# A change to a kernel

A Trainium2 kernel in raw Bass. Each change is traced through the code before it is run; then its result is given, and at the end why.

## The inputs

From the reference program:

~~~python
kernel_name = 'mk_macaron_d1_jaxref_r8_033e99'
~~~

The reference program's inputs, by name, type and shape:

~~~text
L0_attn_x: float32 [4, 1024, 128]
L0_attn_norm1_w: float32 [128]
L0_attn_in_proj_w: float32 [548, 128]
L0_attn_conv_w: float32 [288, 4]
L0_attn_conv_b: float32 [288]
L0_attn_A_log: float32 [4, 16]
L0_attn_dt_bias: float32 [4]
L0_attn_D: float32 [4]
L0_attn_out_proj_w: float32 [128, 256]
L0_attn_norm2_w: float32 [128]
L0_attn_gate_w: float32 [352, 128]
L0_attn_up_w: float32 [352, 128]
L0_attn_down_w: float32 [128, 352]
L0_ffn_sw1: float32 [128, 256]
L0_ffn_sw2: float32 [128, 256]
L0_ffn_sw3: float32 [256, 128]
L0_ffn_ew1: float32 [8, 128, 256]
L0_ffn_ew2: float32 [8, 128, 256]
L0_ffn_ew3: float32 [8, 256, 128]
L0_ffn_rw: float32 [128, 8]
L0_ffn_rb: float32 [8]
~~~

## The kernel

This version passes the check below. Parts that the changes do not touch are left out, as marked.

~~~python
import numpy as np
import concourse.bass as bass
from concourse import mybir
from contextlib import ExitStack
F32 = mybir.dt.float32
F32R = mybir.dt.float32r
U32 = mybir.dt.uint32
I16 = mybir.dt.int16
BF16 = mybir.dt.bfloat16
ALU = mybir.AluOpType
ACT = mybir.ActivationFunctionType
P = 128
TOK = 4096
BT = 512
NB = TOK // BT
TT = BT // P
HID = 256
NE = 8
NT = 2 * TOK // P + NE
NPAIR = NT // 2
STRIDE = TOK + P
DUMMY = NE * STRIDE
# ... lines 23 to 28 stand in the diff
SEQ = TOK // NSEQ
SQ = SEQ // BT
DI = 256
NH = 4
DH = DI // NH
DS = 16
TAPS = 4
CH = 32
CT = P // CH
CB = BT // CH
FF = 352
FC = 3
RMS_EPS = 1e-6
IN_COLS = 2 * DI + 2 * DS + NH
ROUND = 1.5 * 2 ** 23
# ... lines 44 to 48 left out
class Steps:
    def __init__(self, eng, sem, per, turn):
        self.eng, self.sem, self.per, self.turn, self.k = eng, sem, per, turn, 0
    def step(self, instruction):
        self.k += 1
        instruction.then_inc(self.sem, 1)
    def settle(self):
        self.eng.wait_ge(self.sem, self.turn * self.per + self.k)
    def close(self):
        assert self.k == self.per, (self.k, self.per)
# ... lines 59 to 61 left out
    def step(self, instruction):
        self.k += 1
        instruction.then_inc(self.sem, 1)
    def settle(self):
        self.eng.wait_ge(self.sem, self.k)
def macaron(nc, A, out):
    ctx = ExitStack()
    with ctx:
        def sb(name, shape, dt=F32):
            return ctx.enter_context(nc.sbuf_tensor(name, shape, dt))
# ... lines 72 to 75 left out
        xs = nc.dram_tensor("xs", [DUMMY + P, ROW], F32, kind="Internal").ap()
# ... lines 77 to 95 left out
        past = part(0, [P, NT, NE])
        skipped = part(0, [P, NT, NE])
# ... lines 98 to 109 left out
        tile_iota = sb("tile_iota", [P, NT])
        tile_row = sb("tile_row", [P, NT])
# ... lines 112 to 140 left out
        tile_e = sb("tile_e", [P, NT])
        tile_w = sb("tile_w", [P, NT], U32)
        row_f = sb("row_f", [P, NT])
        row_at = sb("row_at", [P, NT], U32)
        dest = sb("dest", [P, NT], U32)
# ... lines 146 to 168 left out
        zt = part(1, [P, TAPS - 1 + BT])
        zn = part(1, [P, TT, P])
        us = sb("us", [P, 2, 2, BT])[:, :, :, :]
        zs = sb("zs", [P, 2, 2, BT])[:, :, :, :]
        t_all = part(1, [P, 6, BT])
        t0, t1, t2, t3, t4, t5 = (t_all[:, n, :] for n in range(6))
        taps_in = us.rearrange("p a b c -> p (a b c)")[:, 0:TAPS * (DI + 2 * DS)]
        columns_in = zs.rearrange("p a b c -> p (a b c)")[:, 0:IN_COLS]
        cfs = part(1, [P, 2, BT])
        bf = sb("bf", [P, TT, CT * P])[:, :, :]
        cfx = sb("cfx", [P, TT, CT * NH * CH])[:, :, :]
        decay = sb("decay", [P, 2, TT, CT * CT + CT + 2])
        amv = sb("amv", [P, 2, TT, 2])
        arstd = sb("arstd", [P, 2, TT])
        phase = sb("phase", [P, 2, CB + 1])
        bc_act = part(1, [P, BT])[0:2 * DS, :]
# ... lines 185 to 190 stand in the diff
        bc_sq = sb("bc_sq", [P, 2 * TT, DS])
        bc_n = sb("bc_n", [P, 3, 2 * TT])
        ctot = sb("ctot", [P, TT, CT])
        cmid = sb("cmid", [P, TT, CT])
        cinc = sb("cinc", [P, TT, CT])
        refs = sb("refs", [P, TT, CT])
        turns = sb("turns", [P, 3, CB])
        phase_c = sb("phase_c", [P, CB])
        phase_b = sb("phase_b", [P, CB])
        state = sb("state", [P, 2, DI])
        state_new = sb("state_new", [P, DI])
        tm = sb("tm", [P, 2, DI + P])
        gram = sb("gram", [P, 2, CT, NH, CH])
        hnt = part(1, [P, BT])
        hb = part(1, [P, TT, P])
# ... lines 206 to 208 left out
        hsm = sb("hsm", [P, 3, TT])
# ... lines 210 to 278 left out
        (amv_ready, arstd_ready, zn_ready, zt_ps_ready, zt_ready, uz_ps_ready, bc_ps_ready, dt_ps_ready, silu_u_done, silu_bc_done, silu_z_done, bct_ps_ready,
# ... lines 280 to 283 left out
         mix_ps_ready, hmv_ready, hr_ready, hn_ready, hnt_ps_ready, hnt_ready,
         gate_ps_ready, up_ps_ready, silu_g_done, hf_ready, ffn_ps_ready, mixer_done,
         oy_ready, chunk_logs_ready, hb_ready, state_clear, own_act, own_dve_pre, own_dve_front, own_dve_back, own_dve_tail, own_pool_pre,
         own_pool_tail, own_pool_refs) = (sem("m_" + n) for n in (
            "amv", "arstd", "zn", "zt_ps", "zt", "uz_ps", "bc_ps", "dt_ps", "silu_u", "silu_bc", "silu_z", "bct_ps", "bc_n2", "bc_norm", "bcn",
# ... lines 289 to 292 left out
            "oy", "chunk_logs", "hb", "state_clear", "own_act", "own_dve_pre", "own_dve_front", "own_dve_back", "own_dve_tail",
            "own_pool_pre", "own_pool_tail", "own_pool_refs"))
        def after(eng, semaphore, value):
            if not (isinstance(value, int) and value <= 0):
                eng.wait_ge(semaphore, value)
# ... lines 298 to 319 left out
        def table(engine, tensor, at, n, top_value):
            return nc.values_load_multi_w_load_instructions(
                tensor[0:1, at:at + n], engines=[engine], min_val=0, max_val=top_value,
                skip_runtime_bounds_check_because="computed on the chip from counts that the shapes bound")[1]
        block = ctx.enter_context(nc.Block())
        @block.sync
        def _(sp):
# ... lines 327 to 347 left out
            sp.dma_start(col[:, :], A["columns"]).then_inc(col_in, 16)
            sp.dma_start(w_z[:, :], A["in_proj_t"][:, 0:DI]).then_inc(wm_in, 16)
            sp.dma_start(w_out[:, :, :], A["out_proj_t"].rearrange("(k p) d -> p k d", p=P)).then_inc(wm_in, 16)
            sp.dma_start(w_gate[:, :], A["gate_t"]).then_inc(wm_in, 16)
            sp.dma_start(w_up[:, :], A["up_t"]).then_inc(wm_in, 16)
            sp.dma_start(w_down[:, 0:2, :], A["down_t"][0:2 * P].rearrange("(k p) d -> p k d", p=P)).then_inc(wm_in, 16)
            sp.dma_start(w_down[0:FF - 2 * P, 2, :], A["down_t"][2 * P:FF]).then_inc(wm_in, 16)
            sp.wait_ge(route_const, ROUTE_CONST)
            sp.dma_start(xs[DUMMY:DUMMY + P, :], fill[:, :]).then_inc(fill_stored, 16)
            sp.wait_ge(fill_stored, 16)
            yv = ys.rearrange("(t p k) d -> p t (k d)", p=P, k=2)
            ov = out.rearrange("b (t p) d -> p (b t) d", p=P)
            for call in range(2):
                sp.wait_ge(pads_ready, call + 1)
                pads = table(mybir.EngineType.SP, pad_row, 0, NE, DUMMY - P)
# ... lines 363 to 374 stand in the diff
                    sp.dma_start(x_tiles[:, i % XIN, :], xs[bass.ds(at[i], P), :]).then_inc(tile_in[i % XIN], 16)
                for r in range(YRING):
                    sp.wait_ge(y_stored[r], 32 * (NPAIR // YRING) * (call + 1))
                ring = BACK[call]
                for n in range(NB):
                    if n >= ring:
                        sp.wait_ge(combined, call * NB + n - ring + 1)
                    sp.dma_start(y_in[call][:, n % ring, :, :], yv[:, n * TT:(n + 1) * TT, :]).then_inc(block_in[n], 16)
            for n in range(NB):
                sp.wait_ge(combined, NB + n + 1)
                sp.dma_start(ov[:, n * TT:(n + 1) * TT, :], x[:, n * TT:(n + 1) * TT, :]).then_inc(out_stored, 16)
            sp.wait_ge(out_stored, 16 * NB)
        def pool_mixer_const(pool):
            m = mixer_const
            pool.memset(restart[:, :, :], 1.0).then_inc(m, 1)
# ... lines 390 to 399 left out
            pool.tensor_scalar(pow_in[:, 2:3], col[:, C_ALOG:C_ALOG + 1], -0.5, None, ALU.mult).then_inc(m, 1)
            pool.wait_ge(m, 11)
            pool.memset(restart[:, :, 0:1], 0.0).then_inc(m, 1)
            pool.memset(restart_small[:, :, 0:1], 0.0).then_inc(m, 1)
            pool.affine_select(out=causal[:, :, :, :], in_=causal[:, :, :, :], compare_op=ALU.is_ge, fill=0.0, base=0,
                               pattern=[[CH, CT], [0, NH], [1, CH]], channel_multiplier=-1).then_inc(m, 1)
            pool.affine_select(out=own_head[:, :], in_=own_head[:, :], compare_op=ALU.is_ge, fill=0.0, base=0,
                               pattern=[[-CH, NH], [0, DH]], channel_multiplier=1).then_inc(m, 1)
            pool.tensor_tensor(root_a[:, :], pow_in[:, 0:1], pow_in[:, 1:2], ALU.pow).then_inc(m, 1)
            pool.tensor_tensor(root_a_inv[:, :], pow_in[:, 0:1], pow_in[:, 2:3], ALU.pow).then_inc(m, 1)
            pool.wait_ge(m, 17)
            pool.affine_select(out=own_head[:, :], in_=own_head[:, :], compare_op=ALU.is_ge, fill=0.0, base=CH - 1,
                               pattern=[[CH, NH], [0, DH]], channel_multiplier=-1).then_inc(m, 1)
        def pool_clear_features(pool):
            pool.memset(bf, 0.0).then_inc(features_clear, 1)
# ... lines 415 to 421 stand in the diff
            var = amv[:, q, :, 1]
            pool.wait_ge(amv_ready, n + 1)
            apart(pool)
            step(pool.tensor_scalar(asmall[:, 0, :], var, LN_EPS, None, ALU.add))
            step(pool.tensor_tensor(arstd[:, q, :], asmall[:, 0, :], minus_half[:, 0, :], ALU.pow))
            step(pool.tensor_tensor(asmall[:, 1, :], arstd[:, q, :], arstd[:, q, :], ALU.mult))
            step(pool.tensor_tensor(asmall[:, 2, :], asmall[:, 1, :], var, ALU.mult))
# ... lines 429 to 435 stand in the diff
                n = SQ * b + q
                pool.wait_ge(bc_n2_ready, n + 1)
                pool.tensor_tensor(bc_n[:, 1, :], bc_n[:, 0, :], half8[:, :], ALU.pow).then_inc(bc_norm_ready, 1)
            def c_places(b, q):
                n = SQ * b + q
                pool.wait_ge(features_clear, 2)
                pool.wait_ge(cf_ready, n + 1)
                apart(pool)
                for h in range(NH):
                    rows = slice(h * CH, (h + 1) * CH)
                    pool.tensor_scalar(cfx[rows].rearrange("p t (j h c) -> p t j h c", j=CT, h=NH)[:, :, :, h, :],
                                       t4[rows].rearrange("p (t j c) -> p t j c", t=TT, j=CT),
                                       1.0, 0.0, ALU.mult, ALU.add).then_inc(cfx_ready, 1)
                pool.wait_ge(cfx_ready, NH * n + NH)
            def log_refs(b, q):
                n = SQ * b + q
                own = Steps(pool, own_pool_refs, 3, n)
                pool.wait_ge(chunk_logs_ready, n + 1)
                own.step(pool.tensor_tensor(refs[:, :, :], cinc[:, :, :], ctot[:, :, :], ALU.subtract))
# ... lines 455 to 458 left out
                for j in range(CT):
                    pool.tensor_tensor(d[:, :, j * CT:(j + 1) * CT],
                                       refs[:, :, j:j + 1].broadcast_to([P, TT, CT]), refs[:, :, :], ALU.subtract)
                own.step(pool.tensor_tensor(d[:, :, CT * CT + CT + 1:], cinc[:, :, CT - 1:CT], refs[:, :, CT - 1:CT],
                                            ALU.subtract))
# ... lines 464 to 470 left out
            def tail(b, q):
                n = SQ * b + q
                own = Steps(pool, own_pool_tail, 3, n)
                def step(instruction):
                    own.step(instruction)
                    own.settle()
                pool.wait_ge(hmv_ready, n + 1)
                step(pool.tensor_tensor(hsm[:, 0, :], hmv[:, :, 0], hmv[:, :, 0], ALU.mult))
                step(pool.tensor_tensor(hsm[:, 1, :], hsm[:, 0, :], hmv[:, :, 1], ALU.add))
                apart(pool)
                step(pool.tensor_scalar(hsm[:, 0, :], hsm[:, 1, :], RMS_EPS, None, ALU.add))
                pool.tensor_tensor(hsm[:, 2, :], hsm[:, 0, :], minus_half[:, 0, :], ALU.pow).then_inc(hr_ready, 1)
                own.close()
            def body(now, next, then):
                if then:
                    pool_norms(pool, *then)
# ... lines 487 to 494 left out
        def pool_route_const(pool):
# ... lines 496 to 503 left out
            pool.iota(tile_iota[:, :], pattern=[[1, NT]], base=0, channel_multiplier=0,
                      allow_small_or_imprecise_dtypes=True).then_inc(route_const, 1)
            pool.iota(tile_row[:, :], pattern=[[P, NT]], base=0, channel_multiplier=0,
# ... lines 507 to 515 left out
        def pool_rstd(pool, own, turn, blocks=1):
            at = slice(turn % NB, turn % NB + blocks)
            pool.wait_ge(mv_ready, turn + blocks)
            own.step(pool.tensor_scalar(var_eps[:, at, :], mv[:, at, :, 1], LN_EPS, None, ALU.add))
            own.settle()
            pool.tensor_tensor(rstd[:, at, :], var_eps[:, at, :], minus_half[:, 0:blocks, :], ALU.pow).then_inc(rstd_ready, blocks)
# ... lines 522 to 555 left out
        @block.gpsimd
        def _(pool):
            own = Own(pool, own_pool)
            pool.memset(ident[:, :], 0.0).then_inc(ident_ready, 1)
            pool.memset(minus_half[:, :, :], -0.5).then_inc(ident_ready, 1)
            pool.wait_ge(ident_ready, 2)
            pool.affine_select(out=ident[:, :], in_=ident[:, :], compare_op=ALU.not_equal, fill=1.0, base=0,
                               pattern=[[-1, P]], channel_multiplier=1).then_inc(ident_ready, 1)
            pool_ffn(pool, own, 0)
            pool_mixer(pool)
            pool_ffn(pool, own, 1)
        def act_mixer_const(act):
            act.wait_ge(conv_in, 32)
            act.activation(w_dt.rearrange("p (h c) -> p h c", h=NH),
                           columns_in[:, IN_COLS - NH:].rearrange("p (h a) -> p h a", a=1).broadcast_to([P, NH, 2 * DS]),
# ... lines 571 to 576 stand in the diff
            def zt_copy(b, q):
                n = SQ * b + q
                act.wait_ge(zt_ps_ready, n + 1)
                after(act, dt_ps_ready, n)
                halo = halo_zero[:, :] if q == 0 else zt[:, BT:]
                own = Steps(act, zt_ready, 2, n)
                own.step(act.activation(zt[:, 0:TAPS - 1], halo, ACT.Copy))
                own.settle()
                own.step(act.activation(zt[:, TAPS - 1:], pf_uz[1], ACT.Copy, scale=col[:, C_NORM1:C_NORM1 + 1]))
            def silu_u(b, q, k):
                n = SQ * b + q
                act.wait_ge(uz_ps_ready, 4 * n + k + 1)
                if k == 0:
                    after(act, y_ready, 2 * (n - 1))
                act.activation(us[:, q, k, :], uz_bank(b, q, 0, k), ACT.Silu,
                               bias=col[:, C_CONVB + k:C_CONVB + k + 1]).then_inc(silu_u_done, 1)
            def silu_bc(b, q):
                n = SQ * b + q
                act.wait_ge(bc_ps_ready, n + 1)
                act.activation(bc_act, pf_uz[0][0:2 * DS], ACT.Silu,
                               bias=col[0:2 * DS, C_CONVBC:C_CONVBC + 1]).then_inc(silu_bc_done, 1)
            def silu_z(b, q, k):
                n = SQ * b + q
                act.wait_ge(uz_ps_ready, 4 * n + k + 3)
                if k == 0:
                    after(act, mix_ps_ready, n - 1)
                act.activation(zs[:, q, k, :], uz_bank(b, q, 1, k), ACT.Silu).then_inc(silu_z_done, 1)
            def dt_parts(b, q):
                n = SQ * b + q
                owns[0] = Steps(act, own_act, 4, n)
                act.wait_ge(dt_ps_ready, n + 1)
                after(act, bf_ready, n)
                act.activation(t1, pf_uz[1], ACT.Relu, bias=col[:, C_DTB:C_DTB + 1])
                owns[0].step(act.activation(t0, pf_uz[1], ACT.Abs, bias=col[:, C_DTB:C_DTB + 1]))
            def softplus(b, q):
                owns[0].settle()
                step(act.activation(t0, t0, ACT.Exp, scale=-1.0))
                act.activation(t0, t0, ACT.Ln, bias=1.0).then_inc(softplus_parts, 1)
            def theta(b, q):
                n = SQ * b + q
                act.wait_ge(dt_ready, n + 1)
                step(act.activation(t0, t1, ACT.Square, scale=root_a[:, :]))
                act.activation(t2, t1, ACT.Copy, scale=root_a[:, :])
                act.activation(t3, t0, ACT.Ln, bias=1.0).then_inc(theta_ready, 1)
            def inverse(b, q):
# ... lines 622 to 624 left out
                act.activation(t4, t4, ACT.Exp, scale=-0.5).then_inc(inv_ready, 1)
                owns[0].close()
            def decays(b, q):
                n = SQ * b + q
                act.wait_ge(decay_args_ready, n + 1)
                act.activation(decay[:, q, :, :], decay[:, q, :, :], ACT.Exp, scale=-0.5).then_inc(decays_ready, 1)
                act.wait_ge(decay_big_ready, n + 1)
                act.activation(cfs[:, q, :], cfs[:, q, :], ACT.Exp, scale=-0.5).then_inc(decays_ready, 1)
                act.activation(t3, t3, ACT.Exp, scale=0.5).then_inc(decays_ready, 1)
# ... lines 634 to 637 left out
            def to_turns(b, q):
                n = SQ * b + q
                act.wait_ge(angle_ready, n + 1)
                act.activation(t2, t2, ACT.Abs, scale=float(1 / (2 * np.pi))).then_inc(turns_ready, 1)
            def sine_c(b, q):
                n = SQ * b + q
                act.wait_ge(phase_c_ready, n + 1)
                act.activation(t4, t4, ACT.Sin, scale=TWO_PI).then_inc(sine_c_done, 1)
            def sine_b(b, q):
                n = SQ * b + q
                act.wait_ge(phase_b_ready, n + 1)
                act.activation(t0, t0, ACT.Sin, scale=TWO_PI).then_inc(sine_b_done, 1)
            def tm_copy(b, q, k):
                act.wait_ge(tm_ps_ready, TT * (SQ * b + q) + k + 1)
                act.activation(tm[:, k % 2, :], pb_t[:, 0:DI + P], ACT.Copy).then_inc(tm_ready, 1)
            def hnt_copy(b, q):
                n = SQ * b + q
                act.wait_ge(hnt_ps_ready, n + 1)
                act.activation(hnt, pb_t, ACT.Copy, scale=col[:, C_NORM2:C_NORM2 + 1]).then_inc(hnt_ready, 1)
            def silu_gate(b, q, c):
                n = SQ * b + q
                rows = slice(0, min(P, FF - c * P))
                act.wait_ge(gate_ps_ready, FC * n + c + 1)
                act.activation(hf[rows, c, :], pb_gate[c][rows], ACT.Silu).then_inc(silu_g_done, 1)
            def body(now, next, then):
                if now and next:
                    dt_parts(*next)
                if now:
                    tm_copy(*now, 1)
                if now and next:
                    softplus(*next)
                if now:
                    tm_copy(*now, 2)
                if now and next:
                    theta(*next)
# ... lines 673 to 678 stand in the diff
                    arctan(*next)
                if then:
                    silu_u(*then, 0)
                if next:
                    to_turns(*next)
                if then:
                    silu_u(*then, 1)
                    silu_z(*then, 0)
                    silu_z(*then, 1)
# ... lines 688 to 693 stand in the diff
                    sine_c(*next)
                    sine_b(*next)
                if now:
                    silu_gate(*now, 1)
                if then:
                    silu_bc(*then)
                if now:
# ... lines 701 to 707 stand in the diff
                softplus(*n)
                theta(*n)
                silu_u(*n, 0)
                silu_u(*n, 1)
                silu_z(*n, 0)
                silu_z(*n, 1)
            in_order(act, enter, body)
        def act_w_hi(act, e):
            act.wait_ge(experts_in[e // 4], 32)
            act.activation(up_hi[:, e, :], w_raw[:, e, :], ACT.Copy).then_inc(w_hi_ready, 1)
        def act_xt(act, turn):
            act.wait_ge(xt_ps_ready, turn + 1)
            if turn >= 2:
                act.wait_ge(b_ps_ready, 2 * (turn - 1))
            act.activation(xt[:, turn % 2, :], ps_t, ACT.Copy).then_inc(xt_ready, 1)
# ... lines 723 to 728 left out
        def act_tanh(act, call):
            act.wait_ge(gap_ready, NB * (call + 1))
            act.activation(gap_tanh[:, :], gap[:, :], ACT.Tanh, scale=0.5).then_inc(tanh_ready, 1)
        def act_split(act, call, p):
# ... lines 733 to 736 left out
            act.activation(xt_hi[:, p % 2, :], ps_tr[:, p % 2, 0:2 * P], ACT.Copy).then_inc(hi_ready, 1)
# ... lines 738 to 744 left out
        def act_hid_t(act, call, p):
# ... lines 746 to 749 left out
            act.activation(hid_t[:, p % 2, :], ps_d, ACT.Copy).then_inc(ht_ready, 1)
# ... lines 751 to 773 left out
        def _(act):
            act.wait_ge(shared_in, 48)
            act.activation(w_shared_down[:, :, :], w_shared_down[:, :, :], ACT.Copy, scale=0.5).then_inc(shared_down_ready, 1)
# ... lines 777 to 781 left out
            dve.wait_ge(conv_in, 32)
            for k in range(TAPS):
                r = dve.tensor_tensor(w_tap[:, k, :], taps_in.rearrange("p (k c) -> p k c", k=TAPS)[:, k, :],
                                      columns_in[:, DI:2 * DI + 2 * DS], ALU.mult)
            r.then_inc(mixer_const_dve, 1)
        def x_tile(b, q, t):
            return x[:, bass.ds(b * SQ * TT + q * TT + t, 1), :]
        def dve_mixer_stats(dve, b, q):
            n = SQ * b + q
            own = Steps(dve, own_dve_pre, 1, n)
            for t in range(TT):
                r = dve.bn_stats(astats[:, t, :], x_tile(b, q, t))
            own.step(r)
            own.settle()
            apart(dve)
# ... lines 797 to 811 stand in the diff
                owns[0].step(instruction)
                owns[0].settle()
            def chunks(t):
                return t.rearrange("p (c n) -> p c n", c=CB)
            def tile_chunks(t):
                return t.rearrange("p (t j c) -> p t j c", t=TT, j=CT)
            def flat(small):
                return small[:, :, :].rearrange("p t j -> p (t j)")
            def spread(small):
                return small.rearrange("p (c a) -> p c a", a=1).broadcast_to([P, CB, CH])
            def x_block(b, q):
                return x[:, bass.ds(b * SQ * TT + q * TT, TT), :]
            def bc_squares(b, q):
                n = SQ * b + q
                owns[0] = Steps(dve, own_dve_front, DVE_FRONT, n)
# ... lines 827 to 830 left out
            def bc_normed(b, q):
                n = SQ * b + q
                dve.wait_ge(bc_norm_ready, n + 1)
                after(dve, rep_ps_ready, n)
# ... lines 835 to 844 left out
            def theta_max(b, q):
                n = SQ * b + q
                dve.wait_ge(theta_ready, n + 1)
                after(dve, cfx_ready, NH * n)
                dve.tensor_scalar(t4, t0, 1.0, None, ALU.max).then_inc(theta_max_ready, 1)
                dve.tensor_scalar(t0, t0, 1.0, float(-np.pi / 2), ALU.is_gt, ALU.mult)
            def log_sums(b, q):
# ... lines 852 to 854 left out
                after(dve, decay_args_ready, n)
# ... lines 856 to 859 left out
                step(dve.tensor_tensor(chunks(t5), chunks(t5), spread(flat(cmid)), ALU.subtract))
                step(dve.tensor_tensor(t3, t5, t3, ALU.subtract))
# ... lines 862 to 869 left out
            def phase_sums(b, q):
# ... lines 871 to 876 left out
                step(dve.tensor_tensor(turns[:, 2, :], turns[:, 0, :], turns[:, 1, :], ALU.subtract))
# ... lines 878 to 885 left out
            def sine_args_c(b, q):
# ... lines 887 to 889 left out
                step(dve.tensor_tensor(t0, t0, t2, ALU.subtract))
                dve.tensor_tensor(t4, t4, t5, ALU.subtract).then_inc(phase_c_ready, 1)
            def sine_args_b(b, q):
                step(dve.tensor_tensor(chunks(t0), chunks(t0), spread(phase_b[:, :]), ALU.add))
                step(dve.tensor_scalar(t5, t0, ROUND, -ROUND, ALU.add, ALU.add))
                dve.tensor_tensor(t0, t0, t5, ALU.subtract).then_inc(phase_b_ready, 1)
# ... lines 896 to 907 left out
            def b_diagonal(b, q):
                dve.wait_ge(features_clear, 1)
                slot = bf
                diagonal = bass.AP(slot.tensor, slot.offset, [slot.ap[0], [CT * P, TT], [P + CH, CT], [1, CH]])
                step(dve.tensor_tensor(diagonal, tile_chunks(t0), tile_chunks(t3), ALU.mult))
            def b_between(b, q):
                slot = bf
                diagonal = bass.AP(slot.tensor, slot.offset, [slot.ap[0], [CT * P, TT], [P + CH, CT], [1, CH]])
                for j in range(1, CT):
                    between = decay[:, q, :, j * CT:j * CT + j].rearrange("p t (i a) -> p t i a", a=1)
                    r = dve.tensor_tensor(slot[:, :, j * P:j * P + j * CH].rearrange("p t (i c) -> p t i c", i=j),
                                          diagonal[:, :, 0:j, :], between.broadcast_to([P, TT, j, CH]), ALU.mult)
                r.then_inc(bf_ready, 1)
            def c_relative(b, q):
                n = SQ * b + q
                dve.wait_ge(cf_ready, n + 1)
                to_chunk = decay[:, q, :, CT * CT:CT * CT + CT].rearrange("p t (j a) -> p t j a", a=1)
                dve.tensor_tensor(tile_chunks(cfs[:, q, :]), tile_chunks(t4), to_chunk.broadcast_to([P, TT, CT, CH]),
# ... lines 926 to 938 stand in the diff
                    dve.memset(state[:, 0, :], 0.0).then_inc(state_clear, 1)
            def gram_copy(b, q, k):
                dve.wait_ge(gram_ps_ready, TT * (SQ * b + q) + k + 1)
                apart(dve)
                dve.copy_predicated(gram[:, k % 2].rearrange("p j h c -> p (j h c)"),
                                    causal[:, :, :, :].rearrange("p j h c -> p (j h c)").bitcast(I16),
                                    pb_gram).then_inc(gram_ready, 1)
            def state_update(b, q, k):
                tile = TT * (SQ * b + q) + k
                if k == 0:
                    back[0] = Steps(dve, own_dve_back, DVE_BACK, SQ * b + q)
                    if q == 0:
                        dve.wait_ge(state_clear, b + 1)
                dve.wait_ge(ds_ps_ready, tile + 1)
                last = CT * CT + CT
# ... lines 954 to 960 left out
            def outputs(b, q, i):
                n = SQ * b + q
                dve.wait_ge(o_ps_ready, TT * n + 2 * i + 2)
                at = slice(2 * i * P, 2 * (i + 1) * P)
                for k in range(2):
                    r = dve.scalar_tensor_tensor(us[:, q, k, at], us[:, q, k, at], col[:, C_D + k:C_D + k + 1],
                                                 pb_o[:, k * 2 * P:(k + 1) * 2 * P], ALU.mult, ALU.add)
                r.then_inc(oy_ready, 1)
            def gated_output(b, q, i):
                n = SQ * b + q
                at = slice(2 * i * P, 2 * (i + 1) * P)
                dve.wait_ge(oy_ready, 2 * n + i + 1)
                dve.tensor_tensor(zs[:, q, :, at], zs[:, q, :, at], us[:, q, :, at], ALU.mult).then_inc(y_ready, 1)
                if i == 1:
                    back[0].close()
            def mixed(b, q):
                n = SQ * b + q
                own = Steps(dve, own_dve_tail, 3, n)
                dve.wait_ge(hb_ready, n + 1)
                dve.wait_ge(mix_ps_ready, n + 1)
                own.step(dve.tensor_tensor(hb, hb, pb_ds.rearrange("p (t d) -> p t d", t=TT), ALU.add))
                own.settle()
                for t in range(TT):
                    r = dve.bn_stats(hstats[:, t, :], hb[:, t, :])
                own.step(r)
                own.step(dve.tensor_tensor(x_block(b, q), x_block(b, q), hb, ALU.add))
                own.settle()
                apart(dve)
                for t in range(TT):
# ... lines 990 to 1001 stand in the diff
                dve.wait_ge(up_ps_ready, FC * n + c + 1)
                dve.wait_ge(silu_g_done, FC * n + c + 1)
                if c == 0:
                    after(dve, ffn_ps_ready, n)
                dve.tensor_tensor(hf[rows, c, :], hf[rows, c, :], pb_up[c][rows], ALU.mult).then_inc(hf_ready, 1)
            def ffn_add(b, q):
                dve.wait_ge(ffn_ps_ready, SQ * b + q + 1)
                dve.tensor_tensor(x_block(b, q), x_block(b, q), pb_down.rearrange("p (t d) -> p t d", t=TT),
                                  ALU.add).then_inc(mixer_done, 1)
            def body(now, next, then):
                if now:
                    gram_copy(*now, 1)
                if then:
                    dve_mixer_stats(dve, *then)
                if now:
                    state_update(*now, 0)
                if next:
                    dt_sum(*next)
                    bc_squares(*next)
                if now:
# ... lines 1022 to 1029 stand in the diff
                    bc_normed(*next)
                if now:
                    gram_copy(*now, 3)
                if next:
                    theta_max(*next)
                if now:
                    state_update(*now, 2)
                if next:
                    angle_in(*next)
                if now:
                    state_update(*now, 3)
                    outputs(*now, 1)
                    gated_output(*now, 1)
                if next:
                    state_start(*next)
                if next:
                    angle(*next)
                    log_sums(*next)
                if now:
# ... lines 1049 to 1056 stand in the diff
                if now:
                    ffn_hidden(*now, 0)
                if next:
                    c_features(*next)
                if now:
                    ffn_hidden(*now, 1)
                if next:
                    b_features(*next)
                if now:
                    ffn_hidden(*now, 2)
                if next:
                    b_diagonal(*next)
                    b_between(*next)
                    gram_copy(*next, 0)
                if now:
# ... lines 1072 to 1087 stand in the diff
        def dve_w_lo(dve, e):
            dve.wait_ge(w_hi_ready, e + 1)
            dve.tensor_tensor(up_lo[:, e, :], w_raw[:, e, :], up_hi[:, e, :].bitcast(F32), ALU.subtract).then_inc(w_lo_ready, 1)
        def block_tiles(n):
            return slice(n * TT, (n + 1) * TT)
        def dve_stats(dve, own, turn):
            for t in range(TT):
                r = dve.bn_stats(stats[:, turn % NB, t, :], x[:, turn % NB * TT + t, :])
            own.step(r)
            own.settle()
            for t in range(TT):
                r = dve.bn_aggr(mv[:, turn % NB, t, :], stats[:, turn % NB, t, :])
            r.then_inc(mv_ready, 1)
        def dve_norm(dve, turn):
            dve.wait_ge(mv_ready, turn + 1)
# ... lines 1103 to 1105 left out
            for t in range(TT):
                at = turn % NB * TT + t
                r = dve.tensor_scalar(rows[:, at, 0:P], x[:, at, :], mv[:, turn % NB, t, 0:1], rstd[:, turn % NB, t:t + 1],
                                      ALU.subtract, ALU.mult)
            r.then_inc(rows_ready, 1)
        def dve_route(dve, own, turn):
# ... lines 1112 to 1123 left out
            dve.tensor_tensor(gap[:, block_tiles(n)], top[:, :, 0], top[:, :, 1], ALU.subtract).then_inc(gap_ready, 1)
# ... lines 1125 to 1150 left out
        def dve_tiles(dve, own, call):
# ... lines 1152 to 1154 left out
            own.step(dve.tensor_tensor(count, base[:, NB, :], region[:, :], ALU.subtract))
# ... lines 1156 to 1163 left out
            shape = [P, NT, NE]
# ... lines 1165 to 1173 left out
            dve.tensor_scalar(row_at[:, :], row_f[:, :], float(DUMMY), None, ALU.min).then_inc(tiles_ready, 1)
            own.step(dve.reduce_sum(tile_e[:, :], past, axis=mybir.AxisListType.X))
            own.settle()
            dve.tensor_scalar(tile_w[:, :], tile_e[:, :], float(NE - 1), None, ALU.min).then_inc(which_ready, 1)
# ... lines 1178 to 1193 left out
        def dve_split(dve, call, p):
            pair = call * NPAIR + p
            dve.wait_ge(hi_ready, pair + 1)
            dve.tensor_tensor(xt_lo[:, p % 2, :], ps_tr[:, p % 2, 0:2 * P], xt_hi[:, p % 2, :].bitcast(F32),
                              ALU.subtract).then_inc(lo_ready, 1)
            for j in range(2):
                i = 2 * p + j
                dve.wait_ge(tile_in[i % XIN], 16 * ((call * NT + i) // XIN + 1))
# ... lines 1202 to 1218 left out
        def dve_combine(dve, own, call, n):
            dve.wait_ge(block_in[n], 16 * (call + 2))
            for k in range(2):
                for t in range(TT):
                    at = n * TT + t
                    r = dve.scalar_tensor_tensor(x[:, at, :], y_in[call][:, n % BACK[call], t, k * P:(k + 1) * P], share[:, k, at:at + 1],
                                                 x[:, at, :], ALU.mult, ALU.add)
# ... lines 1226 to 1288 left out
        def pe_mixer(pe):
# ... lines 1290 to 1293 left out
            def pre(b, q):
                n = SQ * b + q
                pe.wait_ge(zn_ready, n + 1)
                after(pe, softplus_parts, n)
                transposes(pf_uz[1], lambda t: zn[:, t, :]).then_inc(zt_ps_ready, 1)
# ... lines 1299 to 1303 left out
            def project_u(b, q, k):
                n = SQ * b + q
                pe.wait_ge(zt_ready, 2 * n + 2)
                if k == 0:
                    after(pe, bc_n2_ready, n)
# ... lines 1309 to 1332 left out
            def bc_features(b, q):
                n = SQ * b + q
                pe.wait_ge(bcn_ready, n + 1)
                after(pe, bf_ready, n)
                transposes(pf_b, lambda t: bc_rep[:, 2 * t].rearrange("p r n -> p (r n)"))
                transposes(pf_c, lambda t: bc_rep[:, 2 * t + 1].rearrange("p r n -> p (r n)")).then_inc(rep_ps_ready, 1)
            def token_major(b, q, k):
                n = SQ * b + q
                if k == 0:
                    pe.wait_ge(bf_ready, n + 1)
                    after(pe, silu_g_done, FC * n)
# ... lines 1344 to 1348 left out
            def make_gram(b, q, k):
                n = SQ * b + q
                if k == 0:
                    pe.wait_ge(cfx_ready, NH * n + NH)
                    after(pe, silu_g_done, FC * n)
# ... lines 1354 to 1359 left out
            def outputs(b, q, k):
# ... lines 1361 to 1363 left out
                if k == 0:
                    after(pe, hf_ready, FC * n)
                    after(pe, mixer_done, n)
# ... lines 1367 to 1376 left out
                for p in range(2):
                    at = slice(p * 2 * P + (k % 2) * P, p * 2 * P + (k % 2 + 1) * P)
                    pe.matmul(pb_o[:, at], state[:, k % 2, p * P:(p + 1) * P], cfs[:, q, k * P:(k + 1) * P],
                              start=True, stop=False)
                    for i in range(2):
                        h = 2 * p + i
                        r = pe.matmul(pb_o[i * DH:(i + 1) * DH, at], tm[:, k % 2, h * DH:(h + 1) * DH],
                                      gram[:, k % 2, :, h, :], start=False, stop=True)
                r.then_inc(o_ps_ready, 1)
            def out_project(b, q):
# ... lines 1387 to 1389 left out
                for t in range(TT):
                    at = slice(t * P, (t + 1) * P)
                    for k in range(2):
                        r = pe.matmul(pb_ds[:, at], zs[:, q, k, at], w_out[:, k, :], start=(k == 0), stop=(k == 1))
                r.then_inc(mix_ps_ready, 1)
            def h_features(b, q):
                pe.wait_ge(hn_ready, SQ * b + q + 1)
                transposes(pb_t, lambda t: hb[:, t, :]).then_inc(hnt_ps_ready, 1)
# ... lines 1398 to 1406 left out
            def down(b, q):
                n = SQ * b + q
                pe.wait_ge(hf_ready, FC * n + FC)
                for t in range(TT):
                    at = slice(t * P, (t + 1) * P)
                    for c in range(FC):
                        m = min(P, FF - c * P)
                        r = pe.matmul(pb_down[:, at], hf[0:m, c, at], w_down[0:m, c, :], start=(c == 0), stop=(c == FC - 1))
                r.then_inc(ffn_ps_ready, 1)
            def body(now, next, then):
# ... lines 1417 to 1428 left out
                if then:
                    pre(*then)
                if next:
                    bc_features(*next)
                if then:
                    project_u(*then, 0)
                if now:
                    outputs(*now, 3)
                if then:
                    project_u(*then, 1)
                if now:
                    out_project(*now)
                if then:
                    project_z(*then, 0)
                if then:
                    project_z(*then, 1)
                    project_bc(*then)
                if now:
                    h_features(*now)
                if then:
                    project_dt(*then)
# ... lines 1450 to 1468 left out
        def pe_xt(pe, turn):
            pe.wait_ge(rows_ready, turn + 1)
            after(pe, xt_ready, turn)
# ... lines 1472 to 1474 left out
        def pe_logits(pe, turn):
            pe.wait_ge(xt_ready, turn + 1)
            after(pe, logits_read, turn)
# ... lines 1478 to 1480 left out
        def pe_rank(pe, turn):
            pe.wait_ge(chosen_ready, turn + 1)
            after(pe, rank_read, turn)
# ... lines 1484 to 1500 left out
        def pe_down(pe, turn):
            pe.wait_ge(hid_done, 2 * turn + 2)
            after(pe, shared_added, turn)
# ... lines 1504 to 1508 left out
        def pe_tiles_t(pe, call, p):
            pair = call * NPAIR + p
            after(pe, lo_ready, pair - 1)
            for j in range(2):
                i = 2 * p + j
                pe.wait_ge(tile_in[i % XIN], 16 * ((call * NT + i) // XIN + 1))
                r = pe.transpose(ps_tr[:, p % 2, j * P:(j + 1) * P], x_tiles[:, i % XIN, 0:P], ident[:, :])
            r.then_inc(t_ps_ready, 1)
        def pe_up_e(pe, call, p, which):
            pair = call * NPAIR + p
            pe.wait_ge(lo_ready, pair + 1)
            after(pe, hid_e_done, pair - 1)
            for j in range(2):
                hi = up_hi[:, bass.ds(which[2 * p + j], 1), :].rearrange("p a h -> p (a h)")
                lo = up_lo[:, bass.ds(which[2 * p + j], 1), :].rearrange("p a h -> p (a h)")
# ... lines 1524 to 1529 left out
        def pe_hid_t(pe, call, p):
            pair = call * NPAIR + p
            pe.wait_ge(hid_e_done, pair + 1)
            after(pe, ht_ready, pair)
            for j in range(2):
                for k in range(2):
                    at = (2 * j + k) * P
                    r = pe.transpose(ps_d[:, at:at + P], hid[:, p % 2, 0, at:at + P], ident[:, :])
            r.then_inc(ht_ps_ready, 1)
        def pe_down_e(pe, call, p, which):
            pair = call * NPAIR + p
            pe.wait_ge(ht_ready, pair + 1)
            after(pe, answer_ready, pair)
            for j in range(2):
                for k in range(2):
                    at = (2 * j + k) * P
                    r = pe.matmul(ps_k[:, j * P:(j + 1) * P], hid_t[:, p % 2, at:at + P],
                                  w_down_e[:, bass.ds(which[2 * p + j], 1), k, :].rearrange("p a d -> p (a d)"),
                                  start=(k == 0), stop=(k == 1))
            r.then_inc(y_ps_ready, 1)
        def pe_ffn(pe, call):
# ... lines 1551 to 1554 left out
            pe_logits(pe, first)
            if call == 0:
                pe.wait_ge(shared_in, 48)
                pe.wait_ge(rank_const, 3)
                pe.wait_ge(shared_down_ready, 1)
            for n in range(NB):
                turn = first + n
                pe_up(pe, turn, 0)
                if n:
                    pe_down(pe, turn - 1)
                if n + 1 < NB:
                    pe_xt(pe, turn + 1)
                pe_up(pe, turn, 1)
                if n + 1 < NB:
                    pe_logits(pe, turn + 1)
# ... lines 1570 to 1576 stand in the diff
                pe.wait_ge(experts_down_in, 16 * NE)
            pe_tiles_t(pe, call, 0)
# ... lines 1579 to 1586 stand in the diff
                if p >= 1:
                    pe_down_e(pe, call, p - 1, which)
                if p + 3 < NPAIR:
                    pe_tiles_t(pe, call, p + 3)
        @block.tensor
        def _(pe):
            pe.wait_ge(ident_ready, 3)
            pe_ffn(pe, 0)
            pe_mixer_const(pe)
            pe_mixer(pe)
            pe_ffn(pe, 1)
_OUT_SHAPE = (NSEQ, SEQ, P)
def kernel(**inputs):
    import concourse.bacc as bacc
    from concourse.bass_utils import run_bass_kernel_spmd as run
# ... lines 1602 to 1633 left out
~~~

## The check

Each version is built for the chip and then run in the instruction-level simulator with its race detector on. The run must end, and the outputs must be finite and agree with the reference within bounds. A version can fail by a data race, a semaphore race, a deadlock, NaN or inf, wrong values, a read of memory that it has not written, or a refusal by the build. The simulator fills memory that was never written with NaN and refuses most reads of bytes that still belong to an earlier tile. The race detector takes semaphore waits and drains, with what follows from them, as order. Queue order serves between TensorE's matmuls and transposes, except in the row-tile case below; on another engine it does not order a compute instruction's write after an earlier compute instruction's read, whatever the distance. It also counts as data races, when nothing orders them, two engines on one PSUM bank and 32-partition quadrant, reads included; two matmuls from different row tiles of one tiling mode into one bank and quadrant; and two Pool instructions in which different Q7 cores both read or both write the same 16 partitions, the cores being counted from each operand's start partition. A wait on an engine's compute instruction covers its earlier compute instructions. Most reads of SBUF or PSUM bytes last written under another tensor's name are refused, padding included.

## Change 1, to the kernel above

~~~diff
--- before.py
+++ after.py
@@ -23,6 +23,7 @@
 ROW = P + 2
 XIN = 8
 YRING = 4
+GROUP = 16
 BACK = (4, NB)
 LN_EPS = 1e-5
 NSEQ = 4
@@ -185,6 +186,7 @@
         bc_rep = part(1, [P, 2 * TT, 2 * NH * DS]).rearrange("p g (r n) -> p g r n", n=DS)
         astats = sb("astats", [P, TT, 6])
         azr = sb("azr", [P, TT])
+        offset = sb("offset", [P, 2, 2, TT])
         asmall = sb("asmall", [P, 4, TT])
         half8 = sb("half8", [P, 2 * TT])
         bc_tm = sb("bc_tm", [P, 2 * TT, DS])
@@ -363,12 +365,12 @@
                 for e in range(NE):
                     sp.dma_start(xs[bass.ds(pads[e], P), :], fill[:, :]).then_inc(pads_stored, 16)
                 sp.wait_ge(tiles_ready, call + 1)
-                at = list(table(mybir.EngineType.SP, row_at, 0, 18, DUMMY))
+                at = list(table(mybir.EngineType.SP, row_at, 0, GROUP, DUMMY))
                 sp.wait_ge(pads_stored, 16 * NE * (call + 1))
                 sp.wait_ge(scattered, 16 * 2 * TOK // P * (call + 1))
                 for i in range(NT):
-                    if i and i % 18 == 0:
-                        at += list(table(mybir.EngineType.SP, row_at, i, 18, DUMMY))
+                    if i and i % GROUP == 0:
+                        at += list(table(mybir.EngineType.SP, row_at, i, min(GROUP, NT - i), DUMMY))
                     if i >= XIN:
                         sp.wait_ge(t_ps_ready, call * NPAIR + (i - XIN) // 2 + 1)
                         sp.wait_ge(dest_ready, call * NPAIR + (i - XIN) // 2 + 1)
@@ -415,7 +417,7 @@
             pool.memset(cfx, 0.0).then_inc(features_clear, 1)
         def pool_norms(pool, b, q):
             n = SQ * b + q
-            own = Steps(pool, own_pool_pre, 6, n)
+            own = Steps(pool, own_pool_pre, 8, n)
             def step(instruction):
                 own.step(instruction)
                 own.settle()
@@ -429,7 +431,10 @@
             apart(pool)
             step(pool.tensor_scalar(asmall[:, 3, :], asmall[:, 2, :], RMS_EPS, None, ALU.add))
             step(pool.tensor_tensor(asmall[:, 0, :], asmall[:, 3, :], minus_half[:, 0, :], ALU.pow))
-            pool.tensor_tensor(azr[:, :], arstd[:, q, :], asmall[:, 0, :], ALU.mult).then_inc(arstd_ready, 1)
+            step(pool.tensor_tensor(azr[:, :], arstd[:, q, :], asmall[:, 0, :], ALU.mult))
+            step(pool.tensor_scalar(asmall[:, 1, :], amv[:, q, :, 0], -1.0, None, ALU.mult))
+            pool.tensor_tensor(offset[:, q, 0, :], asmall[:, 1, :], azr[:, :], ALU.mult)
+            pool.tensor_tensor(offset[:, q, 1, :], asmall[:, 1, :], arstd[:, q, :], ALU.mult).then_inc(arstd_ready, 1)
             own.close()
         def pool_mixer(pool):
             def bc_norms(b, q):
@@ -571,6 +576,30 @@
                            ACT.Copy).then_inc(mixer_const_act, 1)
         def act_mixer(act):
             owns = [None]
+            def x_tile(b, q, t):
+                return x[:, (b * SQ + q) * TT + t, :]
+            def z_norm(b, q):
+                n = SQ * b + q
+                act.wait_ge(arstd_ready, n + 1)
+                after(act, zt_ps_ready, n)
+                for t in range(TT):
+                    r = act.activation(zn[:, t, :], x_tile(b, q, t), ACT.Identity, bias=offset[:, q, 0, t:t + 1],
+                                       scale=azr[:, t:t + 1])
+                r.then_inc(zn_ready, 1)
+            def h_start(b, q):
+                n = SQ * b + q
+                act.wait_ge(arstd_ready, n + 1)
+                after(act, hnt_ps_ready, n)
+                for t in range(TT):
+                    r = act.activation(hb[:, t, :], x_tile(b, q, t), ACT.Identity, bias=offset[:, q, 1, t:t + 1],
+                                       scale=arstd[:, q, t:t + 1])
+                r.then_inc(hb_ready, 1)
+            def h_norm(b, q):
+                n = SQ * b + q
+                act.wait_ge(hr_ready, n + 1)
+                for t in range(TT):
+                    r = act.activation(hb[:, t, :], hb[:, t, :], ACT.Copy, scale=hsm[:, 2, t:t + 1])
+                r.then_inc(hn_ready, 1)
             def step(instruction):
                 owns[0].step(instruction)
                 owns[0].settle()
@@ -673,6 +702,7 @@
                 if now:
                     tm_copy(*now, 3)
                 if then:
+                    z_norm(*then)
                     zt_copy(*then)
                 if next:
                     inverse(*next)
@@ -688,6 +718,7 @@
                 if next:
                     decays(*next)
                 if now:
+                    h_norm(*now)
                     hnt_copy(*now)
                     silu_gate(*now, 0)
                 if next:
@@ -701,7 +732,9 @@
                     silu_gate(*now, 2)
                 if next:
                     tm_copy(*next, 0)
+                    h_start(*next)
             def enter(n):
+                z_norm(*n)
                 zt_copy(*n)
                 dt_parts(*n)
                 silu_bc(*n)
@@ -797,15 +830,6 @@
             for t in range(TT):
                 r = dve.bn_aggr(amv[:, q, t, :], astats[:, t, :])
             r.then_inc(amv_ready, 1)
-        def dve_mixer_norm(dve, b, q):
-            n = SQ * b + q
-            dve.wait_ge(amv_ready, n + 1)
-            dve.wait_ge(arstd_ready, n + 1)
-            after(dve, zt_ps_ready, n)
-            for t in range(TT):
-                r = dve.tensor_scalar(zn[:, t, :], x_tile(b, q, t), amv[:, q, t, 0:1], azr[:, t:t + 1],
-                                      ALU.subtract, ALU.mult)
-            r.then_inc(zn_ready, 1)
         def dve_mixer(dve, combine):
             owns = [None]
             def step(instruction):
@@ -926,13 +950,6 @@
                                   ALU.mult).then_inc(cfs_ready, 1)
                 owns[0].close()
             back = [None]
-            def h_start(b, q):
-                n = SQ * b + q
-                after(dve, hnt_ps_ready, n)
-                for t in range(TT):
-                    r = dve.tensor_scalar(hb[:, t, :], x_tile(b, q, t), amv[:, q, t, 0:1], arstd[:, q, t:t + 1],
-                                          ALU.subtract, ALU.mult)
-                r.then_inc(hb_ready, 1)
             def state_start(b, q):
                 if q == 0:
                     after(dve, state_ready, TT * (SQ * b + q))
@@ -990,12 +1007,6 @@
                     r = dve.bn_aggr(hmv[:, t, :], hstats[:, t, :])
                 r.then_inc(hmv_ready, 1)
                 own.close()
-            def h_norm(b, q):
-                n = SQ * b + q
-                dve.wait_ge(hr_ready, n + 1)
-                for t in range(TT):
-                    r = dve.tensor_scalar(hb[:, t, :], hb[:, t, :], hsm[:, 2, t:t + 1], None, ALU.mult)
-                r.then_inc(hn_ready, 1)
             def ffn_hidden(b, q, c):
                 n = SQ * b + q
                 rows = slice(0, min(P, FF - c * P))
@@ -1022,8 +1033,6 @@
                     gram_copy(*now, 2)
                     state_update(*now, 1)
                     outputs(*now, 0)
-                if then:
-                    dve_mixer_norm(dve, *then)
                 if now:
                     gated_output(*now, 0)
                 if next:
@@ -1049,8 +1058,6 @@
                     mixed(*now)
                 if next:
                     phase_sums(*next)
-                if now:
-                    h_norm(*now)
                 if next:
                     sine_args_c(*next)
                     sine_args_b(*next)
@@ -1072,16 +1079,13 @@
                     ffn_add(*now)
                 if next:
                     c_relative(*next)
-                    h_start(*next)
             def enter(n):
                 dve.wait_ge(mixer_const, MIXER_CONST)
                 combine(0)
                 dve.wait_ge(combined, 1)
                 dve_mixer_stats(dve, *n)
                 combine(1)
-                combine(2)
-                dve_mixer_norm(dve, *n)
-                for m in range(3, NB):
+                for m in range(2, NB):
                     combine(m)
                 dve.wait_ge(combined, NB)
             in_order(dve, enter, body)
@@ -1570,7 +1574,7 @@
                 pe_rank(pe, turn)
             pe_down(pe, first + NB - 1)
             pe.wait_ge(which_ready, call + 1)
-            which = list(table(mybir.EngineType.PE, tile_w, 0, 18, NE - 1))
+            which = list(table(mybir.EngineType.PE, tile_w, 0, GROUP, NE - 1))
             pe.wait_ge(shared_added, first + NB)
             if call == 0:
                 pe.wait_ge(w_lo_ready, NE)
@@ -1579,8 +1583,8 @@
             pe_tiles_t(pe, call, 1)
             for p in range(-1, NPAIR + 1):
                 if p + 1 < NPAIR:
-                    if p >= 0 and (p + 1) % 9 == 0:
-                        which += list(table(mybir.EngineType.PE, tile_w, 2 * (p + 1), 18, NE - 1))
+                    if p >= 0 and 2 * (p + 1) % GROUP == 0:
+                        which += list(table(mybir.EngineType.PE, tile_w, 2 * (p + 1), min(GROUP, NT - 2 * (p + 1)), NE - 1))
                     pe_up_e(pe, call, p + 1, which)
                 if 0 <= p < NPAIR:
                     pe_hid_t(pe, call, p)
~~~

### Trace

**Step 1, the hunks.**
- GROUP = 16 replaces the literal 18.
- `offset` [P, 2, 2, TT] is a new SBUF tensor.
- The SP address table `row_at` is loaded in groups of GROUP.
- `pool_norms` goes from 6 to 8 own steps. The `azr` product becomes a step, a negated mean goes to `asmall[:, 1]`, and two products go to `offset[:, q]`, the last one incrementing `arstd_ready`.
- ACT gains `z_norm` (writes `zn`), `h_start` and `h_norm` (write `hb`), and their calls in `body` and `enter`.
- DVE loses `dve_mixer_norm`, `h_start`, `h_norm` and their calls. With them go its waits on `arstd_ready`, `hr_ready`, `zt_ps_ready` and `hnt_ps_ready`.
- The combine loop in DVE `enter` now runs from 2.
- The PE table `tile_w` is loaded in groups of GROUP.

**Step 2, the tables.** NT = 2*4096/128 + 8 = 72 and NPAIR = 36. SP loads 16 entries at i = 0, 16, 32, 48 and then `min(16, 72 - 64)` = 8 at i = 64, so `at` holds 72 entries. PE reloads when 2(p+1) is 16, 32, 48 or 64, the last time with 8. `pe_up_e` for pair 8 uses entries 16 and 17, loaded immediately before. Pair 35 uses 70 and 71, which are present. Each load stays inside the 72 columns. This part is sound.

**Step 3, Pool step count.** Steps are: add LN_EPS, pow, mult, mult, add RMS_EPS, pow, `azr`, `asmall[:, 1]`. That is 8, equal to `per`. `own.close()` holds and the waits run 8n+1 to 8n+8. `asmall[:, 1]` is overwritten after its reader (the fourth step) was settled. Both offset products read values that were settled. The `arstd_ready` increment sits on the last product, and a wait on it covers the earlier one.

**Step 4, operand legality.** `bias=offset[:, q, 0, t:t + 1]` and `scale=azr[:, t:t + 1]` are [P, 1] fp32 operands. The Trainium skill's page "ScalarE: Activation LUTs" allows per-partition pointers for both and computes func(scale*x + bias). With bias = -mean*azr the result is (x - mean)*azr, the old value. `offset[:, q, 1]` uses -mean*arstd, which matches the old `h_start`. Values agree.

**Step 5, who orders x, zn and hb?** ACT reads x block n after `arstd_ready`, which follows `amv_ready`, which follows DVE's reads after `combined`. The first write of that x block afterwards is in `mixed`, behind `dve.wait_ge(hb_ready, n + 1)`. `zn` is rewritten only after `after(act, zt_ps_ready, n)`. `hb` is rewritten after `hnt_ps_ready`. `h_norm` waits for `hr_ready`, which comes after `hmv_ready`. DVE's x addition reading `hb` was settled before `hmv`. These hold.

**Step 6, deadlock.** ACT `z_norm(then)` needs only Pool's norms, first in the Pool body, and PE's earlier transposes. `h_norm(now)` sits directly before `hnt_copy(now)`, which already depended on it through PE. `h_start(next)` waits for PE transposes of the block whose `hnt_copy` is already behind. No cycle is visible.

**Step 7, is azr protected?** `azr` is [P, TT], a single slot with no q index. Pool writes it for every n, and its reader was a DVE instruction in `dve_mixer_norm`. The DVE queue then ran the next `dve_mixer_stats`, whose `amv_ready` increment covered that read. The reader is now ACT.
Taking the first trips: `enter(0)` on ACT issues `z_norm(0)`, waiting for `arstd_ready` >= 1 and then reading `azr` four times. On DVE, `enter` runs `dve_mixer_stats(0)`, the combines and `dve.wait_ge(combined, NB)`. The first body with next = block 0 and then = block 1 has `now` empty, so its first DVE work is `dve_mixer_stats(1)`. Inside it are reads of x, writes of `astats`, `own.settle()`, `apart(dve)` and the `amv[:, 1]` writes. None of the printed waits concerns ACT's `z_norm`. It brings `amv_ready` to 2.

**Step 8, the Pool side of that trip.** Pool's body begins `if then: pool_norms(pool, *then)`. For block 1 it waits for `pool.wait_ge(amv_ready, n + 1)` = 2, then settles its own steps, and its seventh step writes `azr`. The waits are on `amv_ready` and `own_pool_pre`, with `apart` left out of the printed lines. Neither waits for `zn_ready`, `zt_ps_ready` or anything later on ACT. ACT's read of `azr` for block 0 and Pool's write for block 1 are therefore unordered on the printed lines. The combines make the gap long in time, but time is not order to the detector.

**Step 9, does a middle trip close it?** In the body with then = n, ACT runs `z_norm(n)` before `inverse(next)`, and DVE's later sine and feature work for next depends on ACT results such as `sine_c`. The following `dve_mixer_stats(n + 1)` is thereby behind the read. So the `azr` gap is open at the first trip, whose enter and body have no such DVE dependence between the two stats.

**Step 10, offset and arstd, two slots.** SQ = 1024/512 = 2, so block n+2 reuses slot q of block n. ACT `h_start(n)` is last in the body where next = n, after `tm_copy(*next, 0)`. In the following body DVE waits for gram tile 1 of n, then runs `dve_mixer_stats(n + 2)`, and Pool rewrites `arstd[:, q]` and `offset[:, q]`. Gram tile 1 should need at most tm copy 0, issued before `h_start`. PE's body lines there are left out, so this is a second probable race, not a settled one. DVE's own rewriting of `amv[:, q]` is safe, since Pool's reads for n precede `arstd_ready`, the whole projection chain and the features of n.

**Step 11, weighing.** Tables, counts, operands and values hold. The removed DVE wait on `arstd_ready`, together with the queue position of the old normalisation, was what protected `azr`. After the move, block 1's Pool write and block 0's ACT read have no chain between them. The slot reuse in `h_start` is a further candidate. A detector that takes only waits and drains as order should report a data race first. Only a wait in unprinted lines, such as `apart` or `in_order`, could close it.

Verdict before the run: it fails with a data race (chance of passing: 10 in 100).

### Result

The version failed with a data race.

~~~text
RaceCondition: Single-core race (core 0)
WRITE(azr) without proper synchronization with prior op READ(azr) which is Activation instruction #144, but this WRITE is only synchronized with Activation instructions through #143.
Prior Instruction I-3444 : ACT Activation wait:S[m_arstd]>=1 out=[dt.float32@arena_set+515:[[9219, 128], [1, 128]]] in=[dt.float32@x_set:[[4096, 128], [1, 128]], dt.float32@offset_set:[[16, 128], [1, 1]], dt.float32@azr_set:[[4, 128], [1, 1]], 0] func=ActivationFunctionType.Identity 
Current Instruction I-2118 :  PL TensorTensor wait:S[m_own_pool_pre]>=14 out=[dt.float32@azr_set:[[4, 128], [1, 4]]] in=[dt.float32@arstd_set+4:[[8, 128], [1, 4]], dt.float32@asmall_set:[[16, 128], [1, 4]]] op=AluOpType.mult  update:S[m_own_pool_pre]++1
~~~

## Trying a fix

Steps 7 and 8 found it: the write waiting for `m_own_pool_pre` >= 14 = 8 + 6 is block 1's `azr` product, and Activation #144 is `z_norm(0)`'s read. Pool needs `zn_ready` >= n, and `hb_ready` >= n - 1 for step 10's reused `arstd` and `offset` slots.

~~~diff
--- before.py
+++ after.py
@@ -424,4 +424,6 @@
             var = amv[:, q, :, 1]
             pool.wait_ge(amv_ready, n + 1)
+            after(pool, zn_ready, n)
+            after(pool, hb_ready, n - 1)
             apart(pool)
             step(pool.tensor_scalar(asmall[:, 0, :], var, LN_EPS, None, ALU.add))
~~~

`zn_ready` >= n puts `z_norm(n - 1)` before the new `azr`; `hb_ready` >= n - 1 puts `h_start(n - 2)` before the slot q writes. Both ACT calls belong to earlier bodies, whose Pool work is already issued, so no cycle appears. Further increments follow on ACT in order, so the counts are safe. The remaining risk is another ordering that the removed DVE waits gave, in arena tiles or left-out lines. Chance of passing: 82 in 100.

The patched version passed the check.

The pass confirms that the reported race on `azr` is gone, without a deadlock; the patched version was not run on a chip. The patch cures the fault. Block 0's `z_norm` stands in `enter`, not in an earlier body, and the Pool work said to be issued includes left-out lines. The `hb_ready` wait was not tested alone. Given up is overlap of Pool's first six steps with `z_norm`; the `zn_ready` wait could stand just before the `azr` product.

## Why change 1 failed

The rule is the check's: waits and drains, with what follows from them, are order. Before the change, the old read and the next `dve_mixer_stats` shared the DVE queue, so Pool's wait on `amv_ready` covered that read. The Trainium skill's architecture page calls unsynchronised access by independent engines a real hazard, so a chip is exposed. The stats and combines between probably make an actual overwrite rare; that is inferred and was not run.

The trace in hindsight. Steps 7 and 8 decided it, and they hold. The result settles the doubt about the unprinted `apart` and `in_order`: neither orders this pair. Step 9's first-trip reading fits the message. Step 11 also credits the removed wait on `arstd_ready`, wrongly for this pair: that wait put the read after its own block's write, and `z_norm` keeps it; against the next block's write only the queue position, with Pool's wait on `amv_ready`, served. Step 10's second race, on `arstd` and `offset`, rested on left-out PE lines and a guess about gram tile 1, and the message does not reach it. The pass does not show that it existed; the patched version excludes it, since block n+2 waits for `hb_ready` >= n+1, which `h_start` of block n supplies.

To carry over. When a read moves to another engine, find each later write of the same buffer and check that some wait or drain, or what follows from one, puts it after the new reader. A semaphore raised on the old engine's queue may have protected the old read only by queue position, above all for a single-slot buffer.
